# A change to a kernel

A Trainium2 kernel in raw Bass. Each change is traced through the code before it is run; then its result is given, and at the end why.

## The inputs

From the reference program:

~~~python
kernel_name = 'mk_adj_resnorm_d1_adj_r2_84905f'
_drawn_inputs = setup_inputs
def setup_inputs(seed: int=0):
    np.random.seed(seed)
    _w = jnp.asarray
    def _rec_inputs():
        import jax
        import jax.numpy as jnp
        _gk = jax.random.key(seed)
        x = -0.0004776 + 1.001 * jax.random.normal(jax.random.fold_in(_gk, 1), (2048, 512), jnp.float32)
        _a = jax.random.bernoulli(jax.random.fold_in(_gk, 2), 0.00195312, (2048, 2048))
        _a = jnp.logical_or(_a, jnp.eye(2048, dtype=bool))
        _af = _a.astype(jnp.float32)
        adj = _af
        return (x, adj)
    x, adj = _rec_inputs()
    def _L0_gnn_setup():
        import jax, jax.numpy as jnp
        import numpy as np
        N, H, E, HEADS = (1500, 512, 10000, 8)
        DK = H // HEADS
        key = jax.random.key(seed)
        k1, k2, k3, k4 = jax.random.split(key, 4)
        inst_feature = jax.random.normal(k1, (N, H), dtype=jnp.float32)
        rel_pair_index = jax.random.randint(k2, (E, 2), 0, N, dtype=jnp.int64)
        agg = jnp.zeros((N, N), dtype=jnp.float32)
        agg = agg.at[rel_pair_index[:, 0], rel_pair_index[:, 1]].set(1.0)
        agg = agg.at[jnp.arange(N), jnp.arange(N)].set(1.0)
        std = float(np.sqrt(2.0 / (H + DK)))
        Wq = jax.random.normal(k3, (H, H), dtype=jnp.float32) * std
        Wk = jax.random.normal(k4, (H, H), dtype=jnp.float32) * std
        bq = jnp.zeros((H,), dtype=jnp.float32)
        bk = jnp.zeros((H,), dtype=jnp.float32)
        return {'inst_feature': inst_feature, 'aggregator_matrix': agg, 'rel_pair_index': rel_pair_index, 'Wq': Wq, 'bq': bq, 'Wk': Wk, 'bk': bk}
    _L0_gnn_all = _L0_gnn_setup()
    _L0_gnn_in = {k: v for k, v in _L0_gnn_all.items() if k in ('rel_pair_index', 'Wq', 'bq', 'Wk', 'bk')}
    del _L0_gnn_all
    return {'x': x, 'adj': adj, 'L0_gnn_rel_pair_index': _L0_gnn_in['rel_pair_index'], 'L0_gnn_Wq': _L0_gnn_in['Wq'], 'L0_gnn_bq': _L0_gnn_in['bq'], 'L0_gnn_Wk': _L0_gnn_in['Wk'], 'L0_gnn_bk': _L0_gnn_in['bk']}
def setup_inputs(seed=0):
    import zlib
    import numpy as np
    out = dict(_drawn_inputs(seed))
    spreads = {'L0_gnn_bq': (0.0, 2.0), 'L0_gnn_bk': (0.0, 2.0)}
    factors = {'L0_gnn_Wq': 57.049, 'L0_gnn_Wk': 76.9}
    for name, (base, spread) in spreads.items():
        noise = np.random.default_rng([zlib.crc32(name.encode()), seed]).standard_normal(out[name].shape)
        drawn = base * np.exp(spread * noise) if base else spread * noise
        out[name] = jnp.asarray(drawn.astype(out[name].dtype))
    for name, factor in factors.items():
        out[name] = (out[name] * factor).astype(out[name].dtype)
    return out
~~~

## The kernel

This version passes the check below. Parts that the changes do not touch are left out, as marked.

~~~python
import concourse.bass as bass
from concourse import mybir
from contextlib import ExitStack
class Chain:
    def __init__(self, engine, sem, base=0):
        self.engine, self.sem, self.base, self.n = engine, sem, base, 0
    def __call__(self, ins):
        self.n += 1
        ins.then_inc(self.sem, 1)
        self.engine.wait_ge(self.sem, self.base + self.n)
def gnn_attention_layernorm_kernel(
    nc: bass.Bass,
# ... lines 13 to 20 left out
):
# ... lines 22 to 25 left out
    P = 128
    N, H = x.shape
    T = N // P
    HT = H // P
    HEADS = 8
    DK = H // HEADS
    E = pairs.shape[0]
    EC = 80
    EP = E // EC
# ... lines 35 to 38 left out
    LO = 2048.0
    PAST = float(2 * N * N)
    XG = 2
    XP = T // XG
    OG = 2
    MB = 2
    Q = 4
    TQ = T // Q
    SA, SB = 8, 16
    LOOP = (2, 8)
# ... lines 49 to 55 stand in the diff
    out_tiles = out.rearrange("(t p) h -> p t h", p=P)
    ax_tiles = ax_dram.rearrange("(t p) h -> p t h", p=P)
    ctx = ExitStack()
    with ctx:
        def sb(name, shape, dt=fp32):
            return ctx.enter_context(nc.sbuf_tensor(name, shape, dt))
# ... lines 62 to 66 left out
        before = sb("before", [P, P])
        after = sb("after", [P, P])
        ones = sb("ones", [P, P])
        iota_f = sb("iota_f", [P, P])
# ... lines 71 to 77 left out
        xs = sb("xs", [P, T, H])
# ... lines 79 to 84 left out
        ax = sb("ax", [P, T, H])
# ... lines 86 to 88 left out
        bias = sb("bias", [P, 2, H])
# ... lines 90 to 122 left out
        cols = sb("cols", [P, 24])
        keyv, subv, dup, cnt, rep, uniq = (cols[:, i:i + 1] for i in range(6))
        hiv, lov, objv, slotv, wcol, owned = (cols[:, i:i + 1] for i in range(6, 12))
        skey_f, k2, place_f, row_f, n_edge, c_edge = (cols[:, i:i + 1] for i in range(12, 18))
        d_edge, one, var1, rstd1, early, shift1 = (cols[:, i:i + 1] for i in range(18, 24))
# ... lines 128 to 137 left out
        sameW = kb[:, 0, :]
        junk = sb("junk", [P, P])
        att1 = sb("att1", [P, HEADS])
        seg = sb("seg", [P, HEADS])
# ... lines 142 to 152 stand in the diff
        dlt = sb("dlt", [P, HEADS])
        pexp = sb("pexp", [P, HEADS])
        x0 = sb("x0", [P, HEADS])
        x1 = sb("x1", [P, HEADS])
# ... lines 157 to 171 left out
        cc = sb("cc", [P, OG])
        dc = sb("dc", [P, OG])
        yb = sb("yb", [P, OG, H])
        yl = sb("yl", [P, OG, H])
# ... lines 176 to 181 stand in the diff
        rstd = sb("rstd", [P, OG])
        shift = sb("shift", [P, OG])
        tp = [pb(f"tp{i}", [P, TQ, P]) for i in range(2)]
        hi_ps = [pb(f"hi_ps{i}", [P, H]) for i in range(2)]
        lo_ps = [pb(f"lo_ps{i}", [P, H]) for i in range(2)]
        ea = pb("ea", [P, H])
        eb = pb("eb", [P, H])
        names = """pairs_in adj_in0 adj_in1 w_in0 w_in1 bias_in const_pool const_dve plain_done
            xh_done diff_done xl_done w_tr w_copied keys_done adjv_in
            mask_done tr_done copy_done mm_done low_done ax_done cd_done t1_done var_done std_done norm_ready
            norm_done yb_free out_done ax_out count_out
            act_sum_done offs_done nch_done
            f_hots_done f_compact_done f_picked_done f_chosen_done f_idx_done f_sub_rows_in f_obj_rows_in f_kb_done f_keyT_done f_keyT_used
# ... lines 195 to 201 stand in the diff
            hotlo_done hotloT_done hotloT_copied mG_done dlt_done exp_done zspread_done z_done key2_done owner_in
            m_final row_exp_done d1_done scaled_done
            obj2_done obj2_rows_in rzG_done wL_done edge_mm_done edge_added hotlo3_done hotloT3_done hotloT3_copied
            g_var_done g_std_done g_norm_ready g_act_norm_done g_dve_norm_done g_out_done
            dve_setup dve_tile dve_plain dve_last dve_flags dve_fast dve_scan dve_max dve_exp dve_rows dve_edges dve_norm
            """.split() + [f"x_in{i}" for i in range(XP)]
        S = {n: ctx.enter_context(nc.semaphore(n)) for n in names}
# ... lines 209 to 211 left out
        def flat(ap):
            return ap.rearrange("p a b -> p (a b)")
# ... lines 214 to 219 left out
        def _(sp):
            def load_adj(t, b):
                if not isinstance(t, int) or t >= 2:
                    sp.wait_ge(S["mask_done"], t - 1)
                rows = adj[t * P:(t + 1) * P, :] if isinstance(t, int) else adj[bass.ds(t * P, P), :]
                sp.dma_start(adjf[:, b, :], rows).then_inc(S[f"adj_in{b}"], 16)
# ... lines 226 to 228 left out
            def store_ax(t, n):
                sp.wait_ge(S["ax_done"], t + n + 2)
                at = slice(t, t + n) if isinstance(t, int) else bass.ds(t, n)
                sp.dma_start(ax_tiles[:, at, :], ax[:, at, :]).then_inc(S["ax_out"], 16)
            def store_pair(t):
                number = t // OG
                sp.wait_ge(S["norm_done"], number + 2)
                at = slice(t, t + OG) if isinstance(t, int) else bass.ds(t, OG)
                sp.dma_start(out_tiles[:, at, :], yb[:, :, :]).then_inc(S["out_done"], 16)
                sp.wait_ge(S["out_done"], 16 * (number + 1))
                sp.nop().then_inc(S["yb_free"], 1)
            sp.dma_start(pr[0:EP], pairs.rearrange("(p c) w -> p c w", p=EP)).then_inc(S["pairs_in"], 16)
# ... lines 241 to 245 left out
            for w, src in enumerate((Wq, Wk)):
                sp.dma_start(wraw[:, w, :, :], src.rearrange("(o p) i -> p o i", p=P)).then_inc(S[f"w_in{w}"], 16)
                if w == 0:
                    load_adj(3, 1)
            for w, src in enumerate((bq, bk)):
                sp.dma_start(bias[:, w, :], src.partition_broadcast(P)).then_inc(S["bias_in"], 16)
            for t in range(4, LOOP[0] + 4):
                load_adj(t, t % 2)
            def step(t, i):
                if not isinstance(t, int) or t + 4 < T:
                    load_adj(t + 4, i)
                if i == 0:
                    store_ax(t - OG, OG)
                elif t is not T - 1:
                    store_pair(t - OG - 1)
            with sp.Fori(LOOP[0], LOOP[1] - 1, 2) as t0:
                for i in range(2):
                    step(t0 + i, i)
            for t in range(LOOP[1], T - 1):
                step(t, t % 2)
                if t == T - 3:
# ... lines 267 to 279 stand in the diff
                with sp.Fori(0, T // OG) as k:
                    sp.wait_ge(S["g_act_norm_done"], k + 2)
                    sp.wait_ge(S["g_dve_norm_done"], k + 2)
                    sp.dma_start(out_tiles[:, bass.ds(k * OG, OG), :],
                                 ax[:, bass.ds(k * OG, OG), :]).then_inc(S["g_out_done"], 16)
                sp.wait_ge(S["g_out_done"], 16 * (T // OG))
        @block.gpsimd
        def _(pool):
# ... lines 288 to 292 left out
            nc.gpsimd.iota(iota_f[:, :], [[1, P]], base=0, channel_multiplier=0,
# ... lines 294 to 299 left out
            nc.gpsimd.affine_select(out=ident[:, :], in_=ones[:, :], compare_op=ALU.is_equal, fill=0.0, base=0,
# ... lines 301 to 321 left out
            pool.wait_ge(S["f_idx_done"], 1)
            rows(g[:, 0, :], x[:, :], si[:, 0:1], "f_sub_rows_in")
            rows(g[:, 1, :], x[:, :], si[:, 1:2], "f_obj_rows_in")
# ... lines 325 to 338 stand in the diff
            pool.wait_ge(S["nch_done"], 1)
            nch = pool.value_load(nch_i[0:1, 0:1], min_val=1, max_val=CH)
            with pool.If(nch > 1):
                last_pair = pool.to_reg(N * N - 1)
                with pool.Fori(1, nch + 1) as turn:
# ... lines 344 to 349 left out
                    pool.indirect_dma_start(
                        out=owner, out_offset=bass.IndirectOffsetOnAxis(ap=skey_i[:, :], axis=0), in_=slot_i[:, :],
                        in_offset=None, bounds_check=last_pair, oob_is_err=False).then_inc(S["owner_out"], 16)
                    pool.wait_ge(S["owner_out"], 16 * turn)
                with pool.Fori(1, nch + 1) as turn:
                    pool.wait_ge(S["nch_done"], 1)
                    pool.wait_ge(S["key2_done"], turn)
                    pool.indirect_dma_start(
                        out=own_g[:, :], out_offset=None, in_=owner,
                        in_offset=bass.IndirectOffsetOnAxis(ap=skey_i[:, :], axis=0),
                        bounds_check=last_pair, oob_is_err=False).then_inc(S["owner_in"], 16)
# ... lines 361 to 365 left out
        def _(act_e):
            a = nc.scalar
            act_e.wait_ge(S["const_dve"], 2)
            a.activation(plain_e0[:, :], self_col[:, :], ACT.Exp, scale=-1.0).then_inc(S["plain_done"], 1)
            a.activation(std[:, 0:1], self_col[:, :], ACT.Copy).then_inc(S["norm_done"], 1)
            a.activation(std[:, 1:2], self_col[:, :], ACT.Copy).then_inc(S["g_act_norm_done"], 1)
            def low_x(i):
                act_e.wait_ge(S["diff_done"], i + 1)
                a.activation(flat(xl[:, i * XG:(i + 1) * XG, :]), diff[:, 0, :], ACT.Copy, scale=LO)\
                    .then_inc(S["xl_done"], 1)
            def copy_quarter(t, b, q):
                act_e.wait_ge(S["tr_done"], Q * t + q + 1)
                a.activation(maskT[:, b, q * TQ:(q + 1) * TQ, :], tp[q % 2][:, :, :], ACT.Copy)\
                    .then_inc(S["copy_done"], 1)
            for i in range(XP):
                act_e.wait_ge(S[f"x_in{i}"], 16)
# ... lines 382 to 391 left out
            def low_out(t, b):
                act_e.wait_ge(S["mm_done"], t + 1)
                act_e.wait_ge(S["ax_done"], t + 1)
                a.activation(low_part[:, b, :], lo_ps[b][:, :], ACT.Copy, scale=1.0 / LO).then_inc(S["low_done"], 1)
            def scaled_x(t):
                number = t // OG
                act_e.wait_ge(S["cd_done"], number + 1)
                act_e.wait_ge(S["yb_free"], number + 1)
# ... lines 400 to 402 left out
            def std_of(t):
                act_e.wait_ge(S["var_done"], t // OG + 1)
                a.activation(std[:, :], mv[:, :, 1], ACT.Sqrt).then_inc(S["std_done"], 1)
            def normalise(t):
                act_e.wait_ge(S["norm_ready"], t // OG + 1)
                for i in range(OG):
                    last = a.activation(yb[:, i, :], yb[:, i, :], ACT.Identity, scale=rstd[:, i:i + 1],
                                        bias=shift[:, i:i + 1])
                last.then_inc(S["norm_done"], 1)
            def step(t, i, hooks={}):
                pair = not (isinstance(t, int) and t < OG)
                for q in range(Q):
                    if pair and (i, q) == (0, 1):
                        scaled_x(t - OG)
                    if pair and (i, q) == (1, 2):
                        normalise(t - OG - 1)
                    for hook in hooks.get(q, ()):
                        hook()
                    if not (isinstance(t, int) and t == T - 1):
                        copy_quarter(t + 1, (i + 1) % 2, q)
                if pair and i == 0:
                    std_of(t - OG)
# ... lines 425 to 437 stand in the diff
            def copy_weights(q):
                for n in range(2 * HT // Q * q, 2 * HT // Q * (q + 1)):
                    act_e.wait_ge(S["w_tr"], n + 1)
                    a.activation(wT[:, n // HT, n % HT, :], (ea, eb)[n % 2][:, :], ACT.Copy)\
                        .then_inc(S["w_copied"], 1)
            def copy_gathered(w, turn, k=""):
                tr, cp = (("subT_done", "subT_copied"), ("objT_done", "objT_copied"))[w]
                act_e.wait_ge(S[k + tr], turn)
                a.activation(gT[:, w, :, :].rearrange("p k e -> p (k e)"), (ea, eb)[w][:, :], ACT.Copy)\
                    .then_inc(S[k + cp], 1)
            def edge_exps():
                act_e.wait_ge(S["f_seg_done"], 1)
                a.activation(pexp[:, :], dlt[:, :], ACT.Exp).then_inc(S["f_exp_done"], 1)
                a.activation(x0[:, :], seg[:, :], ACT.Exp, scale=-1.0).then_inc(S["f_exp_done"], 1)
                a.activation(x1[:, :], seg[:, :], ACT.Exp, scale=-1.0, bias=self_col[:, 0:1])\
                    .then_inc(S["f_exp_done"], 1)
            step(0, 0)
            step(1, 1, {q: [lambda q=q: copy_weights(q)] for q in range(Q)})
            with act_e.Fori(LOOP[0], LOOP[1] - 1, 2) as t0:
                for i in range(2):
                    step(t0 + i, i)
            ACT_HOOKS = {
                12: {1: [lambda: copy_gathered(0, 1, "f_")], 2: [lambda: copy_gathered(1, 1, "f_")]},
                13: {Q: [edge_exps]},
            }
# ... lines 463 to 475 stand in the diff
            with act_e.If(nch > 1):
                with act_e.Fori(0, nch) as c:
                    for w in range(2):
                        copy_gathered(w, c + 1)
                with act_e.Fori(0, nch) as c:
                    act_e.wait_ge(S["dlt_done"], c + 1)
                    a.activation(pexp[:, :], dlt[:, :], ACT.Exp).then_inc(S["exp_done"], 1)
                act_e.wait_ge(S["m_final"], 1)
                a.activation(e0[:, :, :], m_st[:, :, :], ACT.Exp, scale=-1.0).then_inc(S["row_exp_done"], 1)
                a.activation(e1[:, :, :], m_st[:, :, :], ACT.Exp, scale=-1.0,
                             bias=self_col[:, 0:1]).then_inc(S["row_exp_done"], 1)
                act_e.wait_ge(S["d1_done"], 1)
                with act_e.Fori(0, T) as t:
                    a.activation(xs[:, bass.ds(t, 1), :], xs[:, bass.ds(t, 1), :], ACT.Copy,
                                 scale=d1[:, bass.ds(t, 1)]).then_inc(S["scaled_done"], 1)
                with act_e.Fori(0, T // OG) as k:
                    act_e.wait_ge(S["g_var_done"], k + 1)
                    a.activation(std[:, :], mv[:, :, 1], ACT.Sqrt).then_inc(S["g_std_done"], 1)
                    act_e.wait_ge(S["g_norm_ready"], k + 1)
                    a.activation(tile_of(ax, k * OG), yb[:, 0, :], ACT.Identity, scale=rstd[:, 0:1],
                                 bias=shift[:, 0:1]).then_inc(S["g_act_norm_done"], 1)
        @block.tensor
        def _(pe):
            pe.wait_ge(S["const_dve"], 1)
            mm = nc.tensor.matmul
            def transposes(t, b, q):
                if q == 0:
                    pe.wait_ge(S["mask_done"], t + 1)
                if not (isinstance(t, int) and t == 0 and q < 2):
                    pe.wait_ge(S["copy_done"], Q * t + q - 1)
                for j in range(TQ):
                    k = q * TQ + j
                    last = mm(tp[q % 2][:, j, :], mask[:, b, k * P:(k + 1) * P], ident16[:, :], start=True, stop=True)
                last.then_inc(S["tr_done"], 1)
            def products(t, b, q):
                pe.wait_ge(S["copy_done"], Q * t + q + 1)
                if q == 0:
                    pe.wait_ge(S["ax_done"], t + 1)
                for j in range(q * TQ, (q + 1) * TQ):
# ... lines 515 to 517 left out
                    last = mm(lo_ps[b][:, :], maskT[:, b, j, :], xl[:, j, :], start=(j == 0), stop=(j == T - 1))
                if q == Q - 1:
                    last.then_inc(S["mm_done"], 1)
            def step(t, i, hooks={}):
                for q in range(Q):
                    for hook in hooks.get(q, ()):
                        hook()
                    if not (isinstance(t, int) and t == T - 1):
                        transposes(t + 1, (i + 1) % MB, q)
                    products(t, i % 2, q)
            def transpose_weights(q):
                for n in range(2 * HT // Q * q, 2 * HT // Q * (q + 1)):
# ... lines 530 to 532 left out
                    for o in range(HT):
                        last = nc.tensor.transpose((ea, eb)[n % 2][:, o * P:(o + 1) * P],
                                                   wraw[:, n // HT, o, (n % HT) * P:(n % HT + 1) * P], ident[:, :])
                    last.then_inc(S["w_tr"], 1)
# ... lines 537 to 541 left out
            def compact(turn, k=""):
                pe.wait_ge(S[k + "hots_done"], turn)
                for n in range(EC):
                    last = mm(ea[0:3 * SA, 0:SB], hot_a[0:EP, n, :, :].rearrange("p v a -> p (v a)"),
                              hot_b[0:EP, n, :], start=(n == 0), stop=(n == EC - 1))
                last.then_inc(S[k + "compact_done"], 1)
# ... lines 548 to 551 left out
            def keys_across(turn, k=""):
                pe.wait_ge(S[k + "kb_done"], turn)
                for w in range(2):
                    last = nc.tensor.transpose(eb[:, w * P:(w + 1) * P], kb[:, w, :], ident[:, :])
                last.then_inc(S[k + "keyT_done"], 1)
            def gathered_across(w, turn, k=""):
# ... lines 558 to 560 left out
                for i in range(HT):
                    last = nc.tensor.transpose((ea, eb)[w][:, i * P:(i + 1) * P], g[:, w, i * P:(i + 1) * P],
                                               ident[:, :])
                last.then_inc(S[k + ("subT_done", "objT_done")[w]], 1)
            def project(w, turn, k=""):
                pe.wait_ge(S[k + ("subT_copied", "objT_copied")[w]], turn)
                for i in range(HT):
                    last = mm((ea, eb)[w][:, :], gT[:, w, i, :], wT[:, w, i, :], start=(i == 0), stop=(i == HT - 1))
                last.then_inc(S[k + ("q_done", "k_done")[w]], 1)
            def scores_across(turn, k=""):
                pe.wait_ge(S[k + "attB_done"], turn)
                for h in range(HEADS):
                    ps = (ea, eb)[h // 4]
                    last = nc.tensor.transpose(ps[:, (h % 4) * P:(h % 4 + 1) * P], attB[:, h, :], ident[:, :])
                last.then_inc(S[k + "attT_done"], 1)
            def edge_sums():
                pe.wait_ge(S["f_e9_done"], 1)
                mm(ea[:, 0:HEADS + 1], same[:, :], e9[:, :], start=True, stop=True).then_inc(S["f_z_done"], 1)
# ... lines 579 to 590 stand in the diff
                products(0, 0, q)
                if q >= Q - 2:
                    for n in range(2):
                        transposes(1, 1, 2 * (q - Q + 2) + n)
            step(1, 1, {q: [lambda q=q: transpose_weights(q)] for q in range(Q)})
            with pe.Fori(LOOP[0], LOOP[1] - 1, 2) as t0:
                for i in range(2):
                    step(t0 + i, i)
            f = "f_"
            def last_products(half):
                if half == 0:
                    pe.wait_ge(S["copy_done"], Q * T)
                    pe.wait_ge(S["ax_done"], T)
                b = (T - 1) % 2
                for j in range(T):
                    last = mm((lo_ps, hi_ps)[half][b][:, :], maskT[:, b, j, :], (xl, xh)[half][:, j, :],
                              start=(j == 0), stop=(j == T - 1))
                last.then_inc(S["l_halves_done"], 1)
            PE_HOOKS = {
                9: {1: [slot_offsets]},
                10: {1: [lambda: compact(1, f)], 3: [lambda: choose(1, f)]},
# ... lines 612 to 626 stand in the diff
            with pe.If(nch > 1):
                with pe.Fori(0, nch) as c:
                    compact(c + 1)
                    choose(c + 1)
# ... lines 631 to 635 left out
                    scores_across(c + 1)
                    pe.wait_ge(S["maxspread_done"], c + 1)
                    mm(ea[:, 0:T * HEADS], hot_lo[:, :], flat(spread8[:, :, :]),
                       start=True, stop=True).then_inc(S["max_done"], 1)
                with pe.Fori(0, nch) as c:
                    pe.wait_ge(S["hotlo_done"], c + 1)
                    nc.tensor.transpose(eb[:, 0:P], hot_lo[:, :], ident[:, :]).then_inc(S["hotloT_done"], 1)
                    pe.wait_ge(S["hotloT_copied"], c + 1)
                    mm(ea[:, 0:T * HEADS], hot_loT[:, :], flat(m_st[:, :, :]),
                       start=True, stop=True).then_inc(S["mG_done"], 1)
                    pe.wait_ge(S["zspread_done"], c + 1)
                    mm(eb[:, 0:T * (HEADS + 1)], hot_lo[:, :], flat(spread[:, :, :]),
                       start=True, stop=True).then_inc(S["z_done"], 1)
                with pe.Fori(0, nch) as c:
                    pe.wait_ge(S["hotlo3_done"], c + 1)
                    nc.tensor.transpose(eb[:, 0:P], hot_lo[:, :], ident[:, :]).then_inc(S["hotloT3_done"], 1)
# ... lines 652 to 662 left out
        def _(dve):
# ... lines 664 to 666 left out
            v.memset(zeros[:, :], 0.0).then_inc(S["ax_done"], 2)
# ... lines 668 to 681 left out
            def make_mask(t, i, link):
# ... lines 683 to 686 left out
                if not isinstance(t, int) or t >= MB:
                    dve.wait_ge(S["tr_done"], Q * (t - MB + 1))
# ... lines 689 to 691 left out
            def sum_halves(t, b):
                dve.wait_ge(S["low_done"], t + 1)
                v.tensor_tensor(tile_of(ax, t), hi_ps[b][:, :], low_part[:, b, :], ALU.add)\
                    .then_inc(S["ax_done"], 1)
            PLAIN = 7
            def plain_weights(t, link):
                dve.wait_ge(S["mask_done"], t + OG)
                n = count[:, t:t + OG] if isinstance(t, int) else count[:, bass.ds(t, OG)]
                link(v.tensor_scalar(zc[:, :], n, plain_e0[:, 0:1], 1.0, ALU.mult, ALU.add))
                link(v.reciprocal(zc[:, :], zc[:, :]))
                v.tensor_scalar(cc[:, :], zc[:, :], plain_e0[:, 0:1], None, ALU.mult)
                v.tensor_scalar(dc[:, :], zc[:, :], 1.0, None, ALU.add).then_inc(S["cd_done"], 1)
            def plain_rows(t, link):
                dve.wait_ge(S["ax_done"], t + OG + 2)
# ... lines 706 to 718 left out
            def plain_scale(t, link):
                dve.wait_ge(S["std_done"], t // OG + 1)
                dve.wait_ge(S["norm_done"], t // OG + 1)
                link(v.reciprocal(rstd[:, :], std[:, :]))
                link(v.tensor_tensor(shift[:, :], mv[:, :, 0], rstd[:, :], ALU.mult))
                v.tensor_scalar(shift[:, :], shift[:, :], -1.0, None, ALU.mult).then_inc(S["norm_ready"], 1)
            def pair_chain(t, n):
                return Chain(dve, S["dve_plain"], t // OG * PLAIN + n)
            def step(t, i, hooks={}):
                pair = not (isinstance(t, int) and t < OG)
                for hook in hooks.get("first", ()):
                    hook()
                if pair and i == 1:
                    plain_scale(t - OG - 1, pair_chain(t - OG - 1, 5))
                if not (isinstance(t, int) and t + MB >= T):
                    make_mask(t + MB, i, Chain(dve, S["dve_tile"], t + MB))
                for hook in hooks.get("mid", ()):
                    hook()
                if pair and i == 0:
                    plain_rows(t - OG, pair_chain(t - OG, 2))
                if i == 1:
                    plain_weights(t - 1, pair_chain(t - 1, 0))
                for hook in hooks.get("sum", ()):
                    hook()
                sum_halves(t, i)
            lastc = Chain(dve, S["dve_last"])
            def statistics_last(i):
# ... lines 746 to 782 stand in the diff
                step_(v.tensor_scalar(slot_c[0:EP], slot[0:EP], -1.0, float(P), ALU.max, ALU.min))
                v.tensor_scalar(slot_ab[0:EP, 0, :], slot_c[0:EP], 4, None, ALU.arith_shift_right)
                step_(v.tensor_scalar(slot_ab[0:EP, 1, :], slot_c[0:EP], SB - 1, None, ALU.bitwise_and))
                step_(v.tensor_copy(slot_ab16[0:EP], slot_ab[0:EP]))
                v.tensor_tensor(hot_b[0:EP], times(iota16[0:EP, :], EC), wide(slot_ab16[0:EP, 1, :], SB), ALU.is_equal)
                step_(v.tensor_tensor(hot_a[0:EP, :, 2, :], times(iota16[0:EP, 0:SA], EC),
                                      wide(slot_ab16[0:EP, 0, :], SA), ALU.is_equal))
# ... lines 790 to 793 left out
            def pick(turn, k=""):
                dve.wait_ge(S[k + "compact_done"], turn)
                v.tensor_tensor(picked[0:3 * SA], pick_a[0:3 * SA], times(ea[0:3 * SA, 0:SB], SA), ALU.mult)\
                    .then_inc(S[k + "picked_done"], 1)
            def locate(step_, turn, k=""):
                dve.wait_ge(S[k + "chosen_done"], turn)
                step_(v.tensor_copy(se[:, :], eb[:, 0:3]))
                step_(v.tensor_copy(si[:, :], se[:, 0:2]))
                v.scalar_tensor_tensor(out=keyv, in0=se[:, 0:1], scalar=float(N), in1=se[:, 1:2],
# ... lines 803 to 811 left out
                v.tensor_copy(kb[:, :, :], wide(cols[:, 0:2], P)).then_inc(S[k + "kb_done"], 1)
            def repeats(step_, turn, k=""):
# ... lines 814 to 816 left out
                v.tensor_scalar(same[:, :], eb[:, P:2 * P], subv, None, ALU.is_equal).then_inc(S[k + "keyT_used"], 1)
# ... lines 818 to 822 left out
            def score(step_, turn, k=""):
                for w, done in enumerate(("q_done", "k_done")):
                    dve.wait_ge(S[k + done], turn)
                    ins = v.tensor_tensor(qk[:, w, :], (ea, eb)[w][:, :], bias[:, w, :], ALU.add)
                step_(ins)
                step_(v.tensor_tensor(qk[:, 2, :], qk[:, 0, :], qk[:, 1, :], ALU.mult))
                step_(v.tensor_reduce(att1[:, :], qk[:, 2, :].rearrange("p (h d) -> p h d", h=HEADS), AX.X, ALU.add))
                step_(v.tensor_scalar(att1[:, :], att1[:, :], DK ** -0.5, valid, ALU.mult, ALU.mult))
                v.tensor_copy(attB[:, :, :], wide(att1[:, :], P)).then_inc(S[k + "attB_done"], 1)
# ... lines 832 to 838 left out
            fast = Chain(dve, S["dve_fast"])
            f = "f_"
            def find_active():
                fast(v.tensor_tensor(act[0:EP], prf[0:EP, :, 0], prf[0:EP, :, 1], ALU.not_equal))
                dve.wait_ge(S["adjv_in"], 16 * EC)
                fast(v.scalar_tensor_tensor(out=act[0:EP], in0=adjv[0:EP], scalar=1.0, in1=act[0:EP],
                                            op0=ALU.is_equal, op1=ALU.mult))
                v.tensor_tensor_scan(out=incl[0:EP], data0=act[0:EP], data1=zeros[0:EP], initial=0.0,
                                     op0=ALU.add, op1=ALU.add).then_inc(S["act_sum_done"], 1)
            def make_slots():
                dve.wait_ge(S["offs_done"], 1)
                fast(v.tensor_copy(offs[:, :], eb[:, 0:2]))
                fast(v.tensor_scalar(chunk_tmp[:, :], chunk_lo[:, :], offs[:, 1:2], 0.0, ALU.is_lt, ALU.add,
                                     accum_out=nch_f[:, 0:1]))
                v.tensor_scalar(nch_f[:, 1:2], nch_f[:, 0:1], 1.0, None, ALU.max)
                fast(v.tensor_scalar(slot[0:EP], incl[0:EP], offs[0:EP, 0:1], None, ALU.add))
                v.tensor_copy(nch_i[:, :], nch_f[:, 1:2]).then_inc(S["nch_done"], 1)
                fast(v.tensor_tensor(slot[0:EP], slot[0:EP], act[0:EP], ALU.mult))
                fast(v.tensor_scalar(slot[0:EP], slot[0:EP], -1.0, None, ALU.add))
                one_hots(fast, f)
            def place_rows():
                locate(fast, 1, f)
                fast(v.scalar_tensor_tensor(out=place_f, in0=split_f[:, 1:2], scalar=float(T), in1=split_f[:, 0:1],
                                            op0=ALU.mult, op1=ALU.add))
# ... lines 863 to 871 stand in the diff
            def row_maximum():
                largest(fast, 1, f)
                fast(v.tensor_scalar(seg[:, :], seg[:, :], SELF, None, ALU.max))
                v.tensor_tensor(dlt[:, :], att1[:, :], seg[:, :], ALU.subtract).then_inc(S["f_seg_done"], 1)
                v.tensor_copy(e9[:, HEADS:HEADS + 1], uniq)
            def edge_weights():
                dve.wait_ge(S["f_exp_done"], 3)
                v.tensor_scalar(e9[:, 0:HEADS], pexp[:, :], uniq, None, ALU.mult).then_inc(S["f_e9_done"], 1)
            def row_weights():
# ... lines 881 to 883 left out
                fast(v.tensor_tensor(n_edge, count_g[:, :], ea[:, HEADS:HEADS + 1], ALU.subtract))
                fast(v.scalar_tensor_tensor(out=xz[:, :], in0=x0[:, :], scalar=n_edge, in1=x1[:, :],
                                            op0=ALU.mult, op1=ALU.add))
                fast(v.tensor_tensor(xz[:, :], xz[:, :], ea[:, 0:HEADS], ALU.add))
                fast(v.reciprocal(xz[:, :], xz[:, :]))
                fast(v.tensor_scalar(xz[:, :], xz[:, :], 1.0 / HEADS, None, ALU.mult))
                v.scalar_tensor_tensor(out=x0[:, :], in0=x0[:, :], scalar=1.0, in1=xz[:, :], op0=ALU.mult,
                                       op1=ALU.mult, accum_out=c_edge)
                v.scalar_tensor_tensor(out=x1[:, :], in0=x1[:, :], scalar=1.0, in1=xz[:, :], op0=ALU.mult,
                                       op1=ALU.mult, accum_out=d_edge)
                fast(v.scalar_tensor_tensor(out=dlt[:, :], in0=e9[:, 0:HEADS], scalar=1.0, in1=xz[:, :],
# ... lines 895 to 901 stand in the diff
                v.scalar_tensor_tensor(out=g[:, 0, :], in0=g[:, 0, :], scalar=d_edge, in1=eb[:, :],
                                       op0=ALU.mult, op1=ALU.add).then_inc(S["f_pre_done"], 1)
            def finish_rows():
                dve.wait_ge(S["f_pre_done"], 1)
                dve.wait_ge(S["f_ax_in"], 16)
                fast(v.scalar_tensor_tensor(out=g[:, 0, :], in0=axg[:, :], scalar=c_edge, in1=g[:, 0, :],
                                            op0=ALU.mult, op1=ALU.add))
                fast(v.bn_stats(st1[:, :], g[:, 0, :]))
                fast(v.bn_aggr(mv1[:, :], st1[:, :]))
                v.tensor_scalar(var1, mv1[:, 1:2], EPS, None, ALU.add).then_inc(S["f_var_done"], 1)
            def row_shifts():
                dve.wait_ge(S["f_std_done"], 1)
                fast(v.reciprocal(rstd1, rstd1))
                v.tensor_scalar(shift1, mv1[:, 0:1], rstd1, -1.0, ALU.mult, ALU.mult).then_inc(S["f_shift_done"], 1)
            tile = Chain(dve, S["dve_tile"])
            make_mask(0, 0, tile)
            for i in range(XP):
# ... lines 919 to 922 left out
                ins = v.tensor_tensor(diff[:, i % 2, :], flat(xs[:, piece, :]), flat(xh[:, piece, :]), ALU.subtract)
                ins.then_inc(S["diff_done"], 1)
                if i % 2 == 1:
                    dve.wait_ge(S["diff_done"], i + 1)
                    dve.wait_ge(S["xl_done"], i)
                    v.tensor_scalar(flat(xl[:, piece, :]), diff[:, 1, :], LO, None, ALU.mult)\
# ... lines 929 to 932 left out
            step(0, 0)
            step(1, 1)
            with dve.Fori(LOOP[0], LOOP[1] - 1, 2) as t0:
                for i in range(2):
                    step(t0 + i, i)
            DVE_HOOKS = {
                8: {"sum": [find_active]},
# ... lines 940 to 947 stand in the diff
                    dve.wait_ge(S["w_copied"], 2 * HT)
# ... lines 949 to 965 stand in the diff
                return flat(col_all[:, bass.ds(c, 1), i:i + 1])
            def heads_of(tensor, c):
                return flat(tensor[:, bass.ds(c, 1), :])
            with dve.If(nch > 1):
                start = Chain(dve, S["dve_flags"])
                start(v.tensor_scalar(low_part[:, 1, :], lo_ps[(T - 1) % 2][:, :], 1.0 / LO, None, ALU.mult))
                start(v.tensor_tensor(ax[:, T - 1, :], hi_ps[(T - 1) % 2][:, :], low_part[:, 1, :], ALU.add))
                start(v.tensor_copy(slotv, slot0[:, :]))
                start(v.tensor_scalar(slot[0:EP], slot[0:EP], float(P), None, ALU.add))
                STEPS1 = 28
                with dve.Fori(0, nch) as c:
                    step1 = Chain(dve, S["dve_scan"], c * STEPS1)
                    step1(v.tensor_scalar(slot[0:EP], slot[0:EP], -float(P), None, ALU.add))
# ... lines 979 to 985 left out
                    v.tensor_scalar(hot_hi[:, :], iota_f[:, 0:T], hiv, None, ALU.is_equal)
# ... lines 987 to 1009 left out
                with dve.Fori(0, nch) as c:
# ... lines 1011 to 1022 left out
                    v.tensor_copy(hot_loT[:, :], eb[:, 0:P]).then_inc(S["hotloT_copied"], 1)
# ... lines 1024 to 1061 left out
                with dve.Fori(0, nch) as c:
# ... lines 1063 to 1068 left out
                    v.tensor_copy(hot_loT[:, :], eb[:, 0:P]).then_inc(S["hotloT3_copied"], 1)
# ... lines 1070 to 1133 left out
~~~

## The check

Each version is built for the chip and then run in the instruction-level simulator with its race detector on. The run must end, and the outputs must be finite and agree with the reference within bounds. A version can fail by a data race, a semaphore race, a deadlock, NaN or inf, wrong values, a read of memory that it has not written, or a refusal by the build. The simulator fills memory that was never written with NaN and refuses most reads of bytes that still belong to an earlier tile. The race detector takes semaphore waits and drains, with what follows from them, as order. Queue order serves between TensorE's matmuls and transposes, except in the row-tile case below; on another engine it does not order a compute instruction's write after an earlier compute instruction's read, whatever the distance. It also counts as data races, when nothing orders them, two engines on one PSUM bank and 32-partition quadrant, reads included; two matmuls from different row tiles of one tiling mode into one bank and quadrant; and two Pool instructions in which different Q7 cores both read or both write the same 16 partitions, the cores being counted from each operand's start partition. A wait on an engine's compute instruction covers its earlier compute instructions. Most reads of SBUF or PSUM bytes last written under another tensor's name are refused, padding included.

## Change 1, to the kernel above

~~~diff
--- before.py
+++ after.py
@@ -49,7 +49,7 @@
     LAST = T - OG
     assert SA * SB == P and LOOP[0] == OG == MB and (LOOP[1] - LOOP[0]) % OG == 0
     owner = nc.dram_tensor("owner", [N * N, 1], i32, kind="Internal").ap()
-    ax_dram = nc.dram_tensor("ax_dram", [N - P, H], fp32, kind="Internal").ap()
+    ax_dram = nc.dram_tensor("ax_dram", [N - OG * P, H], fp32, kind="Internal").ap()
     count_dram = nc.dram_tensor("count_dram", [N, 1], fp32, kind="Internal").ap()
     adj_flat = adj.rearrange("a (b o) -> (a b) o", o=1)
     x_tiles = x.rearrange("(t p) h -> p t h", p=P)
@@ -142,11 +142,13 @@
         hot_lo = sb("hot_lo", [P, P])
         hot_hi = sb("hot_hi", [P, T])
         hot_loT = sb("hot_loT", [P, P])
-        last_hot = sb("last_hot", [P, P])
-        last_rep = sb("last_rep", [P, P])
-        last_w = sb("last_w", [P, P])
-        none = sb("none", [P, 1])
-        cdl = sb("cdl", [P, 3])
+        last_hot = sb("last_hot", [P, OG, P])
+        last_rep = sb("last_rep", [P, OG, P])
+        last_w = sb("last_w", [P, OG, P])
+        none = sb("none", [P, OG])
+        cl = sb("cl", [P, OG])
+        dl = sb("dl", [P, OG])
+        cl_lo = sb("cl_lo", [P, OG])
         spread = sb("spread", [P, T, HEADS + 1])
         spread8 = sb("spread8", [P, T, HEADS])
         e9 = sb("e9", [P, HEADS + 1])
@@ -176,6 +178,7 @@
         stl = sb("stl", [P, OG, 6])
         mvl = sb("mvl", [P, OG, 2])
         stdl = sb("stdl", [P, OG])
+        shiftl = sb("shiftl", [P, 1])
         stats = sb("stats", [P, OG, 6])
         mv = sb("mv", [P, OG, 2])
         std = sb("std", [P, OG])
@@ -195,7 +198,7 @@
             f_subT_done f_subT_copied f_objT_done f_objT_copied f_q_done f_k_done f_attB_done f_attT_done
             f_place_done f_count_in f_seg_done f_exp_done f_e9_done f_z_done f_sameW_done f_edges_done f_pre_done
             f_ax_in f_var_done f_std_done f_shift_done f_row_done f_row_out
-            l_halves_done l_cols_done l_cd_done l_edges_done l_t1_done l_var_done l_std_done l_norm_done l_out0 l_out1
+            l_halves_done l_cols_done l_cd_done l_edges_done l_shift_done l_var_done l_std_done l_norm_done l_out_done
             hots_done compact_done picked_done chosen_done idx_done sub_rows_in obj_rows_in kb_done keyT_done keyT_used skey_done
             owner_out subT_done subT_copied objT_done objT_copied q_done k_done attB_done attT_done
             maxspread_done max_done
@@ -267,13 +270,11 @@
                     sp.wait_ge(S["mask_done"], T)
                     sp.dma_start(count_dram.rearrange("(p t) o -> p (t o)", p=P), count[:, :])\
                         .then_inc(S["count_out"], 16)
-            store_ax(LAST, 1)
             store_pair(LAST - OG)
             for i in range(OG):
                 sp.wait_ge(S["l_norm_done"], i + 1)
-                sp.dma_start(out_tiles[:, LAST + i, :], yl[:, i, :]).then_inc(S[f"l_out{i}"], 16)
-            for i in range(OG):
-                sp.wait_ge(S[f"l_out{i}"], 16)
+                sp.dma_start(out_tiles[:, LAST + i, :], yl[:, i, :]).then_inc(S["l_out_done"], 16)
+            sp.wait_ge(S["l_out_done"], 16 * OG)
             sp.wait_ge(S["f_row_out"], 16)
             nch = sp.value_load(nch_i[0:1, 0:1], min_val=1, max_val=CH)
             with sp.If(nch > 1):
@@ -325,14 +326,13 @@
             pool.wait_ge(S["f_place_done"], 1)
             pool.wait_ge(S["count_out"], 16)
             rows(count_g[:, :], count_dram, place_i[:, :], "f_count_in")
-            pool.wait_ge(S["ax_out"], 16 * (LAST // OG + 1))
+            pool.wait_ge(S["ax_out"], 16 * (LAST // OG))
             pool.indirect_dma_start(
                 out=axg[:, :], out_offset=None, in_=ax_dram[:, :],
                 in_offset=bass.IndirectOffsetOnAxis(ap=si[:, 0:1], axis=0),
-                bounds_check=(T - 1) * P - 1, oob_is_err=False).then_inc(S["f_ax_in"], 16)
+                bounds_check=LAST * P - 1, oob_is_err=False).then_inc(S["f_ax_in"], 16)
             pool.wait_ge(S["f_row_done"], 1)
             pool.wait_ge(S["out_done"], 16 * (LAST // OG))
-            pool.wait_ge(S["l_out0"], 16)
             pool.indirect_dma_start(
                 out=out[:, :], out_offset=bass.IndirectOffsetOnAxis(ap=row_i[:, :], axis=0), in_=g[:, 0, :],
                 in_offset=None, bounds_check=N - 1, oob_is_err=False).then_inc(S["f_row_out"], 16)
@@ -425,13 +425,6 @@
                 for hook in hooks.get(Q, ()):
                     hook()
                 low_out(t, i)
-            def scaled_last(i):
-                if i == 0:
-                    act_e.wait_ge(S["cd_done"], LAST // OG + 1)
-                else:
-                    act_e.wait_ge(S["l_cd_done"], 1)
-                a.activation(yl[:, i, :], xs[:, LAST + i, :], ACT.Copy, scale=(dc[:, 0:1], cdl[:, 1:2])[i])\
-                    .then_inc(S["l_t1_done"], 1)
             def std_last(i):
                 act_e.wait_ge(S["l_var_done"], i + 1)
                 a.activation(stdl[:, i:i + 1], mvl[:, i, 1:2], ACT.Sqrt).then_inc(S["l_std_done"], 1)
@@ -463,13 +456,14 @@
             for t in range(LOOP[1], T - 1):
                 step(t, t % 2, ACT_HOOKS.get(t, {}))
             normalise(LAST - OG)
-            scaled_last(0)
-            scaled_last(1)
-            std_last(0)
             act_e.wait_ge(S["f_var_done"], 1)
             a.activation(rstd1, var1, ACT.Sqrt).then_inc(S["f_std_done"], 1)
             act_e.wait_ge(S["f_shift_done"], 1)
             a.activation(g[:, 0, :], g[:, 0, :], ACT.Identity, scale=rstd1, bias=shift1).then_inc(S["f_row_done"], 1)
+            std_last(0)
+            act_e.wait_ge(S["l_shift_done"], 1)
+            a.activation(yl[:, 0, :], yl[:, 0, :], ACT.Identity, scale=stdl[:, 0:1], bias=shiftl[:, :])\
+                .then_inc(S["l_norm_done"], 1)
             std_last(1)
             act_e.wait_ge(S["nch_done"], 1)
             nch = act_e.value_load(nch_i[0:1, 0:1], min_val=1, max_val=CH)
@@ -579,12 +573,18 @@
             def edge_rows():
                 pe.wait_ge(S["f_sameW_done"], 1)
                 mm(eb[:, :], sameW, g[:, 1, :], start=True, stop=True).then_inc(S["f_edges_done"], 1)
-            def last_tile_columns():
+            def last_columns():
                 pe.wait_ge(S["f_sameW_done"], 1)
-                mm(tp[0][:, 0, 0:3], last_rep[:, :], cols[:, 17:20], start=True, stop=True)\
-                    .then_inc(S["l_cols_done"], 1)
-            def last_tile_edges():
-                mm(ea[:, :], last_w[:, :], g[:, 1, :], start=True, stop=True).then_inc(S["l_edges_done"], 1)
+                pe.wait_ge(S["copy_done"], Q * T)
+                for i in range(OG):
+                    last = mm(tp[0][:, i, 0:3], last_rep[:, i, :], cols[:, 17:20], start=True, stop=True)
+                last.then_inc(S["l_cols_done"], 1)
+            def last_edges():
+                for i in range(OG):
+                    if i == 1:
+                        pe.wait_ge(S["f_pre_done"], 1)
+                    mm((ea, eb)[i][:, :], last_w[:, i, :], g[:, 1, :], start=True, stop=True)\
+                        .then_inc(S["l_edges_done"], 1)
             for q in range(Q):
                 transposes(0, 0, q)
             for q in range(Q):
@@ -612,15 +612,14 @@
                 11: {1: [lambda: keys_across(1, f)]},
                 12: {0: [lambda: gathered_across(0, 1, f)], 1: [lambda: gathered_across(1, 1, f)],
                      2: [lambda: project(0, 1, f)], 3: [lambda: project(1, 1, f)]},
-                13: {2: [lambda: scores_across(1, f)]},
-                14: {1: [edge_sums]},
+                13: {3: [lambda: scores_across(1, f)]},
+                14: {1: [edge_sums], 3: [edge_rows]},
             }
             for t in range(LOOP[1], T - 1):
                 step(t, t % 2, PE_HOOKS.get(t, {}))
+            last_columns()
+            last_edges()
             last_products(0)
-            last_tile_columns()
-            edge_rows()
-            last_tile_edges()
             last_products(1)
             pe.wait_ge(S["nch_done"], 1)
             nch = pe.value_load(nch_i[0:1, 0:1], min_val=1, max_val=CH)
@@ -746,37 +745,46 @@
                 lastc(v.bn_stats(stl[:, i, :], yl[:, i, :]))
                 lastc(v.bn_aggr(mvl[:, i, :], stl[:, i, :]))
                 v.tensor_scalar(mvl[:, i, 1:2], mvl[:, i, 1:2], EPS, None, ALU.add).then_inc(S["l_var_done"], 1)
-            def rows_before_last():
-                dve.wait_ge(S["l_t1_done"], 1)
-                dve.wait_ge(S["ax_done"], LAST + 3)
-                lastc(v.scalar_tensor_tensor(out=yl[:, 0, :], in0=ax[:, LAST, :], scalar=cc[:, 0:1],
-                                             in1=yl[:, 0, :], op0=ALU.mult, op1=ALU.add))
-                statistics_last(0)
-            def last_low_and_edges():
-                dve.wait_ge(S["l_t1_done"], 2)
-                dve.wait_ge(S["l_halves_done"], 1)
-                lastc(v.scalar_tensor_tensor(out=yl[:, 1, :], in0=lo_ps[(T - 1) % 2][:, :], scalar=cdl[:, 2:3],
-                                             in1=yl[:, 1, :], op0=ALU.mult, op1=ALU.add))
-                dve.wait_ge(S["l_edges_done"], 1)
-                lastc(v.tensor_tensor(yl[:, 1, :], yl[:, 1, :], ea[:, :], ALU.add))
-            def last_high():
-                dve.wait_ge(S["l_halves_done"], 2)
-                lastc(v.scalar_tensor_tensor(out=yl[:, 1, :], in0=hi_ps[(T - 1) % 2][:, :], scalar=cdl[:, 0:1],
-                                             in1=yl[:, 1, :], op0=ALU.mult, op1=ALU.add))
-                statistics_last(1)
             def last_columns():
                 dve.wait_ge(S["l_cols_done"], 1)
-                lastc(v.tensor_scalar(none[:, :], tp[0][:, 0, 2:3], -1.0, 1.0, ALU.mult, ALU.add))
-                v.scalar_tensor_tensor(out=cdl[:, 0:1], in0=cc[:, 1:2], scalar=none[:, :], in1=tp[0][:, 0, 0:1],
-                                       op0=ALU.mult, op1=ALU.add)
-                v.scalar_tensor_tensor(out=cdl[:, 1:2], in0=dc[:, 1:2], scalar=none[:, :], in1=tp[0][:, 0, 1:2],
-                                       op0=ALU.mult, op1=ALU.add).then_inc(S["l_cd_done"], 1)
-                dve.wait_ge(S["l_cd_done"], 1)
-                lastc(v.tensor_scalar(cdl[:, 2:3], cdl[:, 0:1], 1.0 / LO, None, ALU.mult))
-            def last_norm(i):
+                lastc(v.tensor_scalar(none[:, :], tp[0][:, 0:OG, 2], -1.0, 1.0, ALU.mult, ALU.add))
+                v.tensor_tensor(cl[:, :], cc[:, :], none[:, :], ALU.mult)
+                lastc(v.tensor_tensor(dl[:, :], dc[:, :], none[:, :], ALU.mult))
+                v.tensor_tensor(cl[:, :], cl[:, :], tp[0][:, 0:OG, 0], ALU.add)
+                lastc(v.tensor_tensor(dl[:, :], dl[:, :], tp[0][:, 0:OG, 1], ALU.add))
+                lastc(v.tensor_scalar(cl_lo[:, :], cl[:, :], 1.0 / LO, None, ALU.mult))
+            def last_x(i):
+                dve.wait_ge(S["l_edges_done"], i + 1)
+                lastc(v.scalar_tensor_tensor(out=yl[:, i, :], in0=xs[:, LAST + i, :], scalar=dl[:, i:i + 1],
+                                             in1=(ea, eb)[i][:, :], op0=ALU.mult, op1=ALU.add))
+            def last_add(i, part, scale):
+                lastc(v.scalar_tensor_tensor(out=yl[:, i, :], in0=part, scalar=scale[:, i:i + 1],
+                                             in1=yl[:, i, :], op0=ALU.mult, op1=ALU.add))
+            def last_stds(i):
                 dve.wait_ge(S["l_std_done"], i + 1)
                 lastc(v.reciprocal(stdl[:, i:i + 1], stdl[:, i:i + 1]))
-                v.tensor_scalar(yl[:, i, :], yl[:, i, :], mvl[:, i, 0:1], stdl[:, i:i + 1], ALU.subtract, ALU.mult)\
+            def last_tiles():
+                b = (T - 1) % 2
+                plain_scale(LAST - OG, pair_chain(LAST - OG, 5))
+                last_columns()
+                finish_rows()
+                last_x(0)
+                row_shifts()
+                dve.wait_ge(S["ax_done"], LAST + 3)
+                last_add(0, ax[:, LAST, :], cl)
+                statistics_last(0)
+                last_x(1)
+                last_stds(0)
+                v.tensor_scalar(shiftl[:, :], mvl[:, 0, 0:1], stdl[:, 0:1], -1.0, ALU.mult, ALU.mult)\
+                    .then_inc(S["l_shift_done"], 1)
+                dve.wait_ge(S["l_halves_done"], 1)
+                last_add(1, lo_ps[b][:, :], cl_lo)
+                dve.wait_ge(S["l_halves_done"], 2)
+                last_add(1, hi_ps[b][:, :], cl)
+                statistics_last(1)
+                last_stds(1)
+                dve.wait_ge(S["l_norm_done"], 1)
+                v.tensor_scalar(yl[:, 1, :], yl[:, 1, :], mvl[:, 1, 0:1], stdl[:, 1:2], ALU.subtract, ALU.mult)\
                     .then_inc(S["l_norm_done"], 1)
             valid = se[:, 2:3]
             def one_hots(step_, k=""):
@@ -863,9 +871,11 @@
                 v.tensor_copy(place_i[:, :], place_f).then_inc(S["f_place_done"], 1)
             def find_repeats():
                 repeats(fast, 1, f)
-                v.tensor_scalar(last_hot[:, :], iota_f[:, :], float((T - 1) * P), subv, ALU.add, ALU.is_equal)
-                fast(v.tensor_scalar(early, subv, float((T - 1) * P), rep, ALU.is_lt, ALU.mult))
-                v.tensor_scalar(last_rep[:, :], last_hot[:, :], rep, None, ALU.mult)
+                for i in range(OG):
+                    v.tensor_scalar(last_hot[:, i, :], iota_f[:, :], float((LAST + i) * P), subv,
+                                    ALU.add, ALU.is_equal)
+                fast(v.tensor_scalar(early, subv, float(LAST * P), rep, ALU.is_lt, ALU.mult))
+                v.tensor_scalar(flat(last_rep[:, :, :]), flat(last_hot[:, :, :]), rep, None, ALU.mult)
                 fast(v.tensor_scalar(row_f, early, -PAST, PAST, ALU.mult, ALU.add))
                 fast(v.tensor_tensor(row_f, row_f, se[:, 0:1], ALU.add))
                 fast(v.tensor_copy(row_i[:, :], row_f))
@@ -895,7 +905,7 @@
                                             op0=ALU.mult, op1=ALU.mult, accum_out=wcol))
                 v.tensor_scalar(d_edge, d_edge, 1.0, None, ALU.add)
                 fast(v.tensor_scalar(wcol, wcol, c_edge, uniq, ALU.subtract, ALU.mult))
-                v.tensor_scalar(last_w[:, :], last_hot[:, :], wcol, None, ALU.mult)
+                v.tensor_scalar(flat(last_w[:, :, :]), flat(last_hot[:, :, :]), wcol, None, ALU.mult)
                 v.tensor_scalar(sameW, same[:, :], wcol, None, ALU.mult).then_inc(S["f_sameW_done"], 1)
             def rows_but_ax():
                 dve.wait_ge(S["f_edges_done"], 1)
@@ -940,8 +950,9 @@
                 9: {"sum": [make_slots]},
                 10: {"mid": [lambda: pick(1, f)], "sum": [place_rows]},
                 11: {"sum": [find_repeats]},
-                13: {"first": [lambda: score(fast, 1, f)], "sum": [row_maximum]},
-                14: {"first": [edge_weights], "sum": [row_weights]},
+                13: {"first": [lambda: score(fast, 1, f)], "sum": [row_maximum, edge_weights]},
+                14: {"mid": [row_weights],
+                     "sum": [rows_but_ax, lambda: plain_weights(LAST, pair_chain(LAST, 0))]},
             }
             for t in range(LOOP[1], T - 1):
                 if t == LOOP[1]:
@@ -949,17 +960,7 @@
                 if t == 11:
                     dve.wait_ge(S["bias_in"], 32)
                 step(t, t % 2, DVE_HOOKS.get(t, {}))
-            plain_scale(LAST - OG, pair_chain(LAST - OG, 5))
-            plain_weights(LAST, pair_chain(LAST, 0))
-            last_columns()
-            rows_but_ax()
-            rows_before_last()
-            last_low_and_edges()
-            last_norm(0)
-            finish_rows()
-            row_shifts()
-            last_high()
-            last_norm(1)
+            last_tiles()
             dve.wait_ge(S["f_row_out"], 16)
             nch = dve.value_load(nch_i[0:1, 0:1], min_val=1, max_val=CH)
             def column(c, i):
~~~

### Trace

1. The diff in order.
 - `ax_dram` shrinks to N - 256 = 1792 rows.
 - `last_hot`, `last_rep`, `last_w` become [P, 2, P] and `none` [P, 2]; `cdl` gives way to `cl`, `dl`, `cl_lo`; `shiftl` is new.
 - Semaphores: `l_cd_done`, `l_t1_done`, `l_out0`, `l_out1` go; `l_shift_done`, `l_out_done` come.
 - SP: the one-tile `store_ax` goes; both last stores count on `l_out_done`.
 - Pool: the `ax_out` wait falls to 112, the bound to `LAST * P - 1`, and the `l_out0` wait is removed.
 - ACT: `scaled_last` is removed, `std_last(0)` moves after the row work, and ACT normalises `yl[:, 0, :]`.
 - PE: `last_columns` writes two slots of `tp[0]`; `last_edges` writes `ea`, `eb`; `scores_across` moves to 13:3, `edge_rows` to 14:3.
 - DVE: the tail is rewritten as `last_tiles`; `edge_weights` moves into step 13, `row_weights` to step 14 mid, and `rows_but_ax` and `plain_weights(LAST, ...)` to step 14 sum.

2. Stores of ax. T = 16 and LAST = 14. `store_ax(t - OG, OG)` runs at even t from 2 to 14, which is 7 stores covering tiles 0 to 13, or 1792 rows. The new `ax_dram` holds exactly those rows, and the Pool wait is 16 * 7 = 112. The bound is 1791. Gathered rows above it are skipped, as rows of tile 15 were before; whatever first writes `axg` is in lines left out. The counts agree.

3. Output stores. Two DMAs add 16 each to `l_out_done`, and the only wait is for 32. The Trainium skill warns about waits for a partial total when two DMAs share one semaphore; 32 is the full sum, so both have landed by then. Without the `l_out0` wait, could the Pool scatter meet the store of tile 14? `early` now requires `subv < LAST * P = 1792`, and other rows are pushed past N by PAST and dropped. The scatter touches only tiles 0 to 13, whose seven stores are covered by `out_done` 112. This place is disjoint.

4. Hooks of step 13. DVE "first" runs `score`, whose `f_attB_done` lets PE run `scores_across` at q = 3. DVE then runs `plain_scale(10)`, `make_mask(15)` and `plain_weights(12)`, and at "sum" `row_maximum`, which needs `scores_across`. PE at q = 0 to 2 needs `ax_done` 14, reached by `sum_halves(11)`, and copies that ACT makes. ACT at q = 2 needs `norm_ready` of pair 5, given before `row_maximum`. `f_seg_done` then frees `edge_exps`, which ACT reaches after the copies of tile 14; `f_exp_done` 3 frees `edge_weights`. `low_out(13, 1)` follows on ACT, so `sum_halves(13)` gets its value. No cycle appears in step 13.

5. Hooks of step 14, first part. PE at q = 1 runs `edge_sums` after `f_e9_done`, given in step 13. DVE "mid" runs `row_weights` with that sum. `count_g` depends on SP's count store after step 13, which needs `store_pair(10)` and `mask_done` 16, both available. `f_sameW_done` then frees `edge_rows` at PE q = 3. DVE passes to `plain_rows(12)`, which needs `ax_done` 16 (2 + 14 tiles) and ACT's `scaled_x(12)`. That needs `cd_done` 7, given by `plain_weights(12)` in step 13. DVE then reaches "sum", where `rows_but_ax` waits for `f_edges_done`, which arrives.

6. Next in that "sum" list is `lambda: plain_weights(LAST, pair_chain(LAST, 0))`. The chain is `Chain(dve, S["dve_plain"], t // OG * PLAIN + n)`, with PLAIN = 7. Its call does `ins.then_inc(self.sem, 1)` and then `wait_ge(self.sem, self.base + self.n)`. Do the counts still fit the new position?
 - Links per pair: `plain_weights` has 2 at n = 0, `plain_rows` starts at n = 2, and `plain_scale` has 2 at n = 5. Seven per pair leaves 3 for `plain_rows`, matching the bases 2 and 5.
 - First trips: step 1 gives `plain_weights(0)`, 0 to 2. Step 2 gives `plain_rows(0)`, 2 to 5. Step 3 gives `plain_scale(0)`, 5 to 7, then `plain_weights(2)` with base 7, 7 to 9.
 - Middle trip, step 13: `plain_scale(10)` has base 35 + 5 = 40 and goes 40 to 42. `plain_weights(12)` has base 42 and goes 42 to 44.
 - Step 14: `plain_rows(12)` has base 44 and goes 44 to 47.
 In every odd step `plain_scale` of one pair comes before `plain_weights` of the pair after next in the chain's count. The old tail kept this: `plain_scale(LAST - OG, ...)` took 47 to 49, then `plain_weights(LAST, ...)` with base 49 took 49 to 51.

7. In the new order `plain_scale(LAST - OG, pair_chain(LAST - OG, 5))` stands at the top of `last_tiles`, after the whole loop. So at the lambda `dve_plain` is 47. `pair_chain(14, 0)` has base 7 * 7 = 49. The first link, on `v.tensor_scalar(zc[:, :], n, ...)`, raises the semaphore to 48 and then makes DVE wait for 49 + 1 = 50. The two increments that are missing belong to `plain_scale(12)`, which is later on the same DVE queue.

8. Could another source supply them? The printed users of `dve_plain` are only `pair_chain` callers: `step` and the two tail calls, all on DVE. No other engine's printed lines touch it. Could `plain_rows`, partly left out, have more than 3 links? Extra links would accumulate over the pairs and make every later chain wait too weak to order its own read, which does not fit the passing version; fewer would have stalled it. With 3, the wait for 50 meets 48 and never ends.

9. Consequences: DVE never reaches `sum_halves(14)` or `last_tiles`. ACT stalls in `normalise(LAST - OG)` on `norm_ready`, SP in `store_pair(12)` on `norm_done`, and PE in `last_edges` at the latest or at `last_products(0)` on `ax_done` 16, if not met, otherwise later.

10. Remaining places, briefly. `last_columns` on PE waits for `copy_done` 64 before overwriting `tp[0]`; its two matmuls each start their own result in one bank, and the Trainium skill says clearing the written bits leaves data in place, so slot 0 survives. `last_edges` writes `eb` only after `f_pre_done`, which follows DVE's read of it. In `plain_weights(14)`, writing `cc` after `plain_rows(12)` read it is covered by that function's links.

11. The certain fault, on every schedule, is the wait of step 7: DVE waits for increments that its own later instructions would make. The forecast is a deadlock in step 14, with nothing found that fails sooner.

Verdict before the run: it deadlocks (chance of passing: 3 in 100).

### Result

The version deadlocked.

~~~text
DeadlockException: Deadlock detected!
simulate(): machine quiescent with 16 timeline(s) still parked — deadlock:
  core 0 I-163: parked on SemWait { wait: SyncWait { sync_type: semaphore, id: 127, ant_name: Some("norm_done"), wait_mode: sem_ge_imm, wait_value: Some(8), wait_reg: None }, receive_overhead_ns: 0 }
  core 0 I-2581: parked on SemWait { wait: SyncWait { sync_type: semaphore, id: 230, ant_name: Some("dve_plain"), wait_mode: sem_ge_imm, wait_value: Some(50), wait_reg: None }, receive_overhead_ns: 7 }
  core 0 I-3222: parked on SemWait { wait: SyncWait { sync_type: semaphore, id: 97, ant_name: Some("barrier_Pool_Activation_PE_DVE_SP_release"), wait_mode: sem_ge_imm, wait_value: Some(1), wait_reg: None }, receive_overhead_ns: 12 }
  core 0 I-494: parked on SemWait { wait: SyncWait { sync_type: semaphore, id: 166, ant_name: Some("f_row_done"), wait_mode: sem_ge_imm, wait_value: Some(1), wait_reg: None }, receive_overhead_ns: 8 }
  core 0 I-839: parked on SemWait { wait: SyncWait { sync_type: semaphore, id: 126, ant_name: Some("norm_ready"), wait_mode: sem_ge_imm, wait_value: Some(7), wait_reg: None }, receive_overhead_ns: 8 }
[cut]
~~~

## Trying a fix

Step 7 found it: I-2581's `dve_plain` wait of 50 is that link. `norm_ready` 7, `norm_done` 8 and `f_row_done` 1 follow; the message is cut. The two calls need bases in their new order; exchanging their chains keeps the early weights.

~~~diff
--- before.py
+++ after.py
@@ -766,5 +766,5 @@
             def last_tiles():
                 b = (T - 1) % 2
-                plain_scale(LAST - OG, pair_chain(LAST - OG, 5))
+                plain_scale(LAST - OG, pair_chain(LAST, 0))
                 last_columns()
                 finish_rows()
@@ -953,5 +953,5 @@
                 13: {"first": [lambda: score(fast, 1, f)], "sum": [row_maximum, edge_weights]},
                 14: {"mid": [row_weights],
-                     "sum": [rows_but_ax, lambda: plain_weights(LAST, pair_chain(LAST, 0))]},
+                     "sum": [rows_but_ax, lambda: plain_weights(LAST, pair_chain(LAST - OG, 5))]},
             }
             for t in range(LOOP[1], T - 1):
~~~

Each call has two links, so `plain_weights(LAST, ...)` now takes 47 to 49 and `plain_scale(LAST - OG, ...)` 49 to 51; the total is unchanged. The early writes of `cc` and `dc` follow `plain_rows(12)`, which likely waits for ACT's read of `dc`. The rewritten tail, hidden until now, shows no cycle in its waits, though left-out lines, above all the filling of `axg`, leave some doubt. A pass is likely. Chance of passing: 82 in 100.

The patched version passed the check.

The run confirms that the exchanged bases end the deadlock and that the tail passes the check; the patched version was not run on a chip. The patch cures the fault: it adds no wait, keeps both calls where change 1 put them and gives up no overlap. No other printed place needs mending. What the forecast says of `plain_rows(12)` and of `axg` remains a guess at left-out lines.

## Why change 1 failed

The code decides the rule: where only one queue raises the semaphore, a chain's base must not exceed the links already issued on it, or the wait for `self.base + self.n` is never met; a smaller base lets that wait pass before its own link is done. Before the change, the tail protected these lines by running `plain_scale(LAST - OG, ...)` ahead of `plain_weights(LAST, ...)`, so both bases fitted. A chip would hang too, since no instruction that can run supplies the increments.

The trace in hindsight. The trace's forecast was right, and by the reported cause: steps 6 and 7 decided it.

Step 9 is false in "PE in `last_edges` at the latest". `f_pre_done` comes from `rows_but_ax`, ahead of the lambda; `copy_done` reaches 64 in ACT's step 14; and `ax_done` is 2 + 14 = 16, so `last_products(0)` passes as well. PE meets no printed wait before its `nch` branch that DVE's stall holds back; it likely sits at the barrier release of I-3222, whose engine the message does not name.

Step 10's claim about `plain_rows(12)` reading `cc`, and step 2's about `axg`, rest on left-out lines. The three links of `plain_rows` were inferred. The 50 in the message confirms the base, not the 48; the patched version's end shows that the count reaches 47 before the moved call, as the inference requires.

Step 6's "the pair after next" is a slip: its own figures show the next pair, as in step 13 with `plain_scale(10)` of pair 5 before `plain_weights(12)` of pair 6. Step 1 is false in saying that `l_cd_done` goes: its printed uses go, but its name stays in the new list of semaphores.

To carry over. When a change moves a call whose chain has a computed base on a shared semaphore, recount the links issued before it in the new order: a link that the base counts but that now stands later on the same queue makes the wait unreachable.
